# A change to a kernel

A Trainium2 kernel in raw Bass. Each change is traced through the code before it is run; then its result is given, and at the end why.

## The inputs

From the reference program:

~~~python
kernel_name = 'mk_gps_d2_gnn_r8_1495c2'
~~~

The reference program's inputs, by name, type and shape:

~~~text
x: float32 [6250, 256]
src: int32 [200000]
dst: int32 [200000]
edge_type_8: int32 [200000]
node_type_4: int32 [6250]
L0_gnn_k_linears: float32 [4, 256, 256]
L0_gnn_q_linears: float32 [4, 256, 256]
L0_gnn_v_linears: float32 [4, 256, 256]
L0_gnn_a_linears: float32 [4, 256, 256]
L0_gnn_relation_att: float32 [8, 4, 64, 64]
L0_gnn_relation_msg: float32 [8, 4, 64, 64]
L0_gnn_relation_pri: float32 [8, 4]
L0_gnn_skip: float32 [4]
L0_mix_Wqkv: float32 [1536, 256]
L0_mix_Wout: float32 [256, 512]
L0_mix_bout: float32 [256]
L0_ffn_attention_mask: float32 [8, 1, 1, 512]
L0_ffn_wr: float32 [256, 1]
L0_ffn_br: float32 [1]
L0_ffn_w1: float32 [256, 1024]
L0_ffn_b1: float32 [1024]
L0_ffn_w2: float32 [1024, 256]
L0_ffn_b2: float32 [256]
L1_gnn_W1: float32 [256, 64]
L1_gnn_b1: float32 [64]
L1_gnn_g1: float32 [64]
L1_gnn_be1: float32 [64]
L1_gnn_W2: float32 [64, 2]
L1_gnn_b2: float32 [2]
L1_gnn_g2: float32 [2]
L1_gnn_be2: float32 [2]
L1_gnn_Wd: float32 [2, 256]
L1_gnn_bd: float32 [256]
L1_mix_w_norm1: float32 [256]
L1_mix_w_qkv: float32 [256, 768]
L1_mix_w_out: float32 [256, 256]
L1_mix_b_out: float32 [256]
L1_mix_w_norm2: float32 [256]
L1_ffn_Wr: float32 [256, 8]
L1_ffn_br: float32 [8]
L1_ffn_W1: float32 [8, 256, 256]
L1_ffn_b1: float32 [8, 256]
L1_ffn_g1: float32 [8, 256]
L1_ffn_be1: float32 [8, 256]
L1_ffn_m1: float32 [8, 256]
L1_ffn_v1: float32 [8, 256]
L1_ffn_W2: float32 [8, 256, 256]
L1_ffn_b2: float32 [8, 256]
L1_ffn_g2: float32 [8, 256]
L1_ffn_be2: float32 [8, 256]
L1_ffn_m2: float32 [8, 256]
L1_ffn_v2: float32 [8, 256]
L1_ffn_Wo: float32 [8, 256, 256]
L1_ffn_bo: float32 [8, 256]
~~~

## The kernel

This version passes the check below. Parts that the changes do not touch are left out, as marked.

~~~python
from contextlib import ExitStack
import numpy as np
import concourse.bass as bass
from concourse import mybir
F32 = mybir.dt.float32
I32 = mybir.dt.int32
BF16 = mybir.dt.bfloat16
U32 = mybir.dt.uint32
ALU = mybir.AluOpType
ACT = mybir.ActivationFunctionType
AX = mybir.AxisListType
P = 128
# ... lines 13 to 15 left out
NT = 50
# ... lines 17 to 21 left out
G = 8
# ... lines 23 to 28 left out
CW = C_V + D
NS = 52
FAR = 1 << 20
HOTS = G * P + G * NT
# ... lines 33 to 40 left out
        self.eng, self.sem, self.n, self.base = eng, sem, 0, 0
# ... lines 42 to 63 left out
def wait_count(eng, sem, count):
    if not (isinstance(count, int) and count <= 0):
        eng.wait_ge(sem, count)
# ... lines 67 to 73 left out
def index_tables(nc, sem, bank, c, dram, src, dst, etype, ntype):
    with ExitStack() as ctx:
# ... lines 76 to 127 left out
        ready, gathered, turned, copied, stored = (sem(x) for x in (
# ... lines 129 to 133 left out
        def _(sp):
# ... lines 135 to 165 left out
            sp.wait_ge(copied, RB)
# ... lines 167 to 174 left out
        def _(v):
# ... lines 176 to 184 left out
            ch.done(v.tensor_scalar(node[:], c["iota"][:, 0:NT], fifty[:], None, ALU.add))
# ... lines 186 to 199 left out
            ch.done(v.tensor_scalar(kind_f[:], c["iota"][0:1, 0:NS], first_tile[0:1, 1:2], None, ALU.is_ge))
            ch.link(v.scalar_tensor_tensor(base[:], first_tile[:], float(P), bank[4][:, 0:4], ALU.mult, ALU.add))
            ch.done(v.scalar_tensor_tensor(kind_f[:], c["iota"][0:1, 0:NS], first_tile[0:1, 2:3], kind_f[:], ALU.is_ge, ALU.add))
            ch.link(v.tensor_tensor(rank[:], rank[:], base[:].unsqueeze(2).broadcast_to([P, 4, NT]), ALU.add))
            ch.done(v.scalar_tensor_tensor(kind_f[:], c["iota"][0:1, 0:NS], first_tile[0:1, 3:4], kind_f[:], ALU.is_ge, ALU.add))
# ... lines 205 to 212 left out
            ch.done(v.tensor_tensor(tile_hot, c["iota"][:, 0:NS].unsqueeze(1).broadcast_to([P, NT, NS]),
                                    at_of[:, 1, :].unsqueeze(2).broadcast_to([P, NT, NS]), ALU.is_equal))
            ch.done(v.tensor_tensor(place_hot, c["iota"][:].unsqueeze(1).broadcast_to([P, NT, P]),
# ... lines 216 to 230 left out
            ch.done(v.tensor_scalar(edge_of[:], c["iota"][:, 0:NB - 1].unsqueeze(1).broadcast_to([P, RB, NB - 1]),
# ... lines 232 to 300 left out
            for b in range(RB):
# ... lines 302 to 310 left out
                v.tensor_copy(tile_f[:, 0:1], slot[:]).then_inc(copied, 1)
# ... lines 312 to 328 left out
        def _(t):
# ... lines 330 to 342 left out
            for b in range(RB):
                if b >= 2:
                    t.wait_ge(copied, b - 1)
# ... lines 346 to 348 left out
def constants(nc, sb, sem):
    ident = sb("ident", [P, P])
    iota_i = sb("iota_i", [P, P], I32)
    iota = sb("iota", [P, P])
# ... lines 353 to 359 left out
    with nc.Block() as block:
        @block.gpsimd
        def _(g):
            g.memset(ident[:], 0.0).then_inc(made, 1)
            g.iota(iota_i[:], pattern=[[1, P]], base=0, channel_multiplier=0).then_inc(made, 1)
            g.iota(pcol_i[:], pattern=[[0, 1]], base=0, channel_multiplier=1).then_inc(made, 1)
            g.iota(tile_no_i[:], pattern=[[P, RB]], base=0, channel_multiplier=1).then_inc(made, 1)
# ... lines 367 to 370 left out
        def _(v):
            v.wait_ge(made, 4)
            v.tensor_copy(iota[:], iota_i[:]).then_inc(ready, 1)
# ... lines 374 to 377 left out
    return dict(ident=ident, iota=iota, pcol=pcol, tile_no=tile_no, ones=ones, zero=zero, ready=ready, n=6)
# ... lines 379 to 381 left out
def node_tables(nc, sem, psum, bank, c, dram, x_in, w, wqkv, wout, wmix):
    INNER = MH * DK
    with ExitStack() as ctx:
# ... lines 385 to 612 left out
        def _(a):
# ... lines 614 to 617 left out
            def weights_of(j):
                t_ = a.value_load(kinds[0:1, j:j + 1], min_val=0, max_val=3)
                wait_count(a, kv_made, j - 1)
                a.activation(wsl[:, j % 2], wkv[:, :, bass.ds(t_, 1), :].rearrange("p k t d -> p k (t d)"), ACT.Copy
                             ).then_inc(picked, 1)
            def take_half(j, half):
# ... lines 624 to 629 left out
                a.activation((km, vm)[half][:, j % 2], y, ACT.Copy).then_inc(halves_taken, 1)
# ... lines 631 to 634 left out
            def take_q(j):
# ... lines 636 to 638 left out
                a.activation(q[:, j % 2, :], bank[0][:, D:2 * D], ACT.Copy).then_inc(q_taken, 1)
            def high(j, n):
# ... lines 641 to 644 left out
                a.activation(tab[:, j % 2, :, kind * D + cc * P + DK:kind * D + cc * P + P],
                             bank[3 + n % 2 * 2].rearrange("p (r n) -> p r n", r=R), ACT.Copy).then_inc(high_taken, 1)
# ... lines 647 to 742 left out
PACK = G // 2
BITS = 6
def blocks_of(eng, packed, k):
    word = eng.value_load(packed[0:1, bass.ds(k, 1)], min_val=0, max_val=2 ** (PACK * BITS) - 1)
    return [((word >> (n * BITS)) & (2 ** BITS - 1)).with_bounds(min_val=0, max_val=NB - 1) for n in range(PACK)]
def pack_blocks(v, ch, blocks, packed_f, packed):
    four = blocks[:].rearrange("p (m n) -> p m n", n=PACK)
    ch.link(v.tensor_copy(packed_f[:], four[:, :, PACK - 1]))
    for n in range(PACK - 2, -1, -1):
        ch.link(v.scalar_tensor_tensor(packed_f[:], packed_f[:], float(2 ** BITS), four[:, :, n], ALU.mult, ALU.add))
    ch.link(v.tensor_copy(packed[:], packed_f[:]))
def attention_edges(nc, sem, psum, bank, c, dram):
    CHUNK = 16
    with ExitStack() as ctx:
# ... lines 757 to 773 left out
        step_sums = sbt("step_sums", [P, PACK, CW])
        blocks = step_sums[0:1].rearrange("p m n -> p (m n)")[:, 0:T // 2].bitcast(I32)
        packed_f = step_sums[0:1].rearrange("p m n -> p (m n)")[:, T // 2:T // 2 + T // G]
# ... lines 777 to 793 left out
        def _(sp):
# ... lines 795 to 824 left out
            sp.wait_ge(sum_added, GROUPS * PACK)
# ... lines 826 to 829 left out
        def _(g):
# ... lines 831 to 838 left out
            for i in range(1, ITER):
                for s in range(SLOTS):
                    g.wait_ge(index_ready, i * SLOTS + s + 1)
                    for n in range(G):
                        if n % 2 == 0:
                            g.wait_ge(sum_made, ((i - 1) * SLOTS + s) * PACK + n // 2 + 1)
# ... lines 845 to 847 left out
        def _(v):
            def turn(i, s, scores, rest, adds):
# ... lines 850 to 854 left out
                def add(n):
                    if not adds:
                        return
                    v.wait_ge(sum_copied, ka * PACK + n + 1)
                    if n or not isinstance(ka, int) or ka:
                        v.wait_ge(sum_added, ka * PACK + n)
                    o = acc[:, bass.ds(at[n], 1), :].rearrange("p b n -> p (b n)")
                    v.tensor_tensor(o, o, step_sums[:, n, :], ALU.add).then_inc(sum_added, 1)
# ... lines 863 to 919 left out
        def _(a):
            def copy(i, s):
                k = i * SLOTS + s
                if not isinstance(k, int) or k:
                    a.wait_ge(sum_added, k * PACK)
                    a.wait_ge(carry_stored, k * 16)
                for n in range(PACK):
                    a.wait_ge(sum_made, k * PACK + n + 1)
                    a.activation(step_sums[:, n, :], bank[4 + n % 2][:, 0:CW], ACT.Copy).then_inc(sum_copied, 1)
# ... lines 929 to 933 left out
            def store(i, s):
                k = i * SLOTS + s
                a.wait_ge(sum_copied, k * PACK + PACK)
                a.dma_start(dram["carry"][bass.ds(k * G, G)].rearrange("(m x) n -> x m n", x=2), step_sums[BW:P, :, :]
                            ).then_inc(carry_stored, 16)
            def mark(i, s):
                wait_after(a, scored, i, s)
                a.wait_ge(col_ready, i * SLOTS + s + 1)
                a.activation(kv[:, s, :, KC + C_LAST], col[:, s, 1, :], ACT.Copy).then_inc(marked[s], 1)
                a.activation(kv[:, s, :, KC + C_CNT], c["ones"][:, 0:G], ACT.Copy).then_inc(marked[s], 1)
            def places(i, s):
                k = i * SLOTS + s
                a.wait_ge(col_ready, k + 1)
                wait_count(a, sum_made, k * PACK)
                for n in range(G):
                    a.activation(ohs[:, n, :], c["iota"][:], ACT.Square, bias=col[:, s, 0, n:n + 1], scale=-1.0
# ... lines 950 to 955 left out
            def indices(i, s):
# ... lines 957 to 959 left out
                a.activation(index[:, s, :], in_chunk(k, slice(0, 1)).rearrange("p c g -> p (c g)").bitcast(I32), ACT.Copy
                             ).then_inc(index_ready, 1)
            def columns(i, s):
# ... lines 963 to 966 left out
                a.activation(col[:, s], in_chunk(k, slice(1, 3)), ACT.Copy).then_inc(col_ready, 1)
# ... lines 968 to 977 left out
        def _(t):
# ... lines 979 to 1000 left out
            def total(i, s):
# ... lines 1002 to 1006 left out
                for n in range(G):
                    m = n // 2
                    if n % 2 == 0 and (not isinstance(k, int) or k * PACK + m > 1):
                        t.wait_ge(sum_copied, k * PACK + m - 1)
# ... lines 1011 to 1019 left out
def merge_carried(nc, sem, psum, bank, c, dram):
    with ExitStack() as ctx:
# ... lines 1022 to 1032 left out
        final_p, before = sbt("final_p", [P, 1]), sbt("before", [P, RB])
# ... lines 1034 to 1079 left out
        def _(a):
# ... lines 1081 to 1084 left out
            for b in range(RB):
                a.wait_ge(added, b + 1)
                a.activation(tot[:, b, :], bank[5 + b % 2][:, 0:CW], ACT.Copy).then_inc(kept, 1)
# ... lines 1088 to 1172 left out
def after_attention(nc, sem, psum, bank, c, wmix, w, dram, x_out, dinv):
    with ExitStack() as ctx:
# ... lines 1175 to 1178 left out
        S = 8
# ... lines 1180 to 1238 left out
        def _(a):
            a.wait_ge(w_in, 64)
            a.activation(sg[:], skip[:], ACT.Sigmoid).then_inc(sg_ready, 1)
            for j in range(NS):
                a.wait_ge(turned, j + 1)
                wait_count(a, made, j - S + 1)
                a.activation(aggt[:, j % S].rearrange("p c n -> p (c n)"), bank[j % 4][:, 0:D], ACT.Copy).then_inc(aggt_ready, 1)
# ... lines 1246 to 1315 left out
def layernorm_scores(nc, sem, c, x_dram, base_out, w, score, rs, shift):
    S = 3
    with ExitStack() as ctx:
# ... lines 1319 to 1330 left out
        w_in, eps_ready, iota_made, dve = (sem(f"ls_{n}") for n in ("w_in", "eps", "iota", "dve"))
# ... lines 1332 to 1345 left out
        def _(g):
            g.iota(node_i[:], pattern=[[P, NT]], base=0, channel_multiplier=1).then_inc(iota_made, 1)
# ... lines 1348 to 1397 left out
def routed_ffn(nc, sem, psum, bank, c, w, score, rs, shift, x_in, x_out):
# ... lines 1399 to 1402 left out
    with ExitStack() as ctx:
# ... lines 1404 to 1415 left out
        before, tot, upto = sbt("before", [P, NT]), sbt("tot", [P, NT]), sbt("upto", [P, NT])
# ... lines 1417 to 1444 left out
        def _(g):
            g.affine_select(out=tri[:], in_=c["ones"][:], compare_op=ALU.is_gt, fill=0.0, base=0, pattern=[[1, P]],
                            channel_multiplier=-1).then_inc(tri_made, 1)
            g.iota(node_i[:], pattern=[[P, NT]], base=1, channel_multiplier=1).then_inc(iota_made, 1)
# ... lines 1449 to 1517 left out
        def _(a):
            def take(i):
# ... lines 1520 to 1522 left out
                a.activation(xt[:, i % 2, :, 0:cols], bank[6].rearrange("p (c n) -> p c n", c=2)[:, :, 0:cols], ACT.Copy).then_inc(taken, 1)
# ... lines 1524 to 1538 left out
        def _(v):
# ... lines 1540 to 1555 left out
            def search(half):
                for r in range(ROUNDS):
                    q = float(4 ** (ROUNDS - 1 - r))
                    j = half * ROUNDS + r
                    ch.link(v.tensor_scalar(cand[:], c["iota"][:, 1:4], q, low[:], ALU.mult, ALU.add))
# ... lines 1561 to 1601 left out
            for k in range(NT // PIECE):
# ... lines 1603 to 1605 left out
                ch.done(v.tensor_tensor(tile_hot[:, a:b, :], c["iota"][:, 0:FT].unsqueeze(1).broadcast_to([P, PIECE, FT]),
                                        over(at[:, 1, :]), ALU.is_equal))
                ch.done(v.tensor_tensor(place_hot[:, a:b, :], c["iota"][:].unsqueeze(1).broadcast_to([P, PIECE, P]),
# ... lines 1609 to 1664 left out
def layernorm_first_product(nc, sem, bank, c, x_dram, xt, xn_dram, w1, y_dram, y3_dram, dinv, rs1):
    with ExitStack() as ctx:
# ... lines 1667 to 1736 left out
                wait_after(v, sd_ready, i, s)
                v.reciprocal(rs[:, s], sd[:, s]).then_inc(rs_ready[s], 1)
                wait_after(v, rs_ready, i, s)
                wait_after(v, turned, i, s, 2)
                wait_after(v, stored, i, s, 2, per=16)
                wait_after(v, squared, i, s, 2, per=LT)
                for n in range(LT):
                    v.tensor_scalar(xn[:, s, n, :], x[:, s, n, :], mv[:, s, n, 0:1], rs[:, s, n:n + 1],
                                    ALU.subtract, ALU.mult).then_inc(xn_ready[s], 1)
            def take(i, s):
                wait_after(v, turned, i, s)
                first = (i * 2 + s) * LT * P
                for cc in range(2):
                    for n in range(3):
                        w = min(2, LT - 2 * n)
                        v.tensor_copy(xt[:, cc, first + 2 * n * P:first + (2 * n + w) * P].rearrange("p (t n) -> p t n", n=P),
                                      bank[3 * s + n][:, 0:w * D].rearrange("p (t c n) -> p t c n", c=2, n=P)[:, :, cc, :]
                                      ).then_inc(taken[s], 1)
            def take_y(i, s):
                k = i * 2 + s
                wait_after(v, y_made, i, s)
                wait_after(v, y_stored, i, s, 2, per=16)
                wait_after(v, part_less, i, s, 2, per=2)
                v.tensor_tensor(y[:, s], bank[6 + s][:, 0:LT * HID].rearrange("p (t n) -> p t n", n=HID),
                                dinv[:, k * LT:(k + 1) * LT].unsqueeze(2).broadcast_to([P, LT, HID]), ALU.mult
                                ).then_inc(y_ready[s], 1)
            v.memset(eps_rms[:], EPS_RMS).then_inc(eps_ready, 1)
            v.memset(eps[:], EPS_LN).then_inc(eps_ready, 1)
            spelled_out(groups, 2, ((0, normalise), (1, statistics), (-1, take), (-2, take_y)))
            v.wait_ge(rms_ready, 1)
            v.reciprocal(rs1[:], rs1[:]).then_inc(rms_done, 1)
            v.wait_ge(rms_done, 1)
        @block.scalar
        def _(a):
            a.wait_ge(eps_ready, 2)
            def root(i, s):
                wait_after(a, var_ready, i, s, per=LT)
                wait_after(a, rs_ready, i, s, 2)
                a.activation(sd[:, s, :], mv[:, s, :, 1], ACT.Sqrt, bias=eps[:]).then_inc(sd_ready[s], 1)
            def squares(i, s):
                k = i * 2 + s
                for n in range(LT):
                    wait_after(a, xn_ready, i, s, per=LT, less=LT - 1 - n)
                    if k or n >= 2:
                        m = k * LT + n - 2
                        wait_count(a, squared[m // LT % 2], m // LT // 2 * LT + m % LT + 1)
                    a.activation(junk[:, (k * LT + n) % 2, :], xn[:, s, n, :], ACT.Square,
                                 accum_out=ss[:, k * LT + n:k * LT + n + 1]).then_inc(squared[s], 1)
            def take_parts(i, s):
                wait_after(a, y_ready, i, s)
                wait_after(a, y3_stored, i, s, 2, per=16)
                a.activation(y3[:, s, :, 0, :], y[:, s], ACT.Copy).then_inc(part_taken[s], 1)
                for n in range(2):
                    wait_after(a, part_less, i, s, per=2, less=1 - n)
                    a.activation(y3[:, s, :, n + 1, :], less[:, s, n], ACT.Copy).then_inc(part_taken[s], 1)
            spelled_out(groups, 2, ((0, root), (-1, squares), (-3, take_parts)))
            for s in range(2):
                a.wait_ge(squared[s], groups // 2 * LT)
            a.activation(rs1[:], ss[:], ACT.Sqrt, bias=eps_rms[:], scale=1.0 / D).then_inc(rms_ready, 1)
        @block.tensor
        def _(t):
            t.wait_ge(w_in, 16)
            def turn(i, s):
                wait_after(t, taken, i, s, 2, per=6)
                for n in range(LT):
                    wait_after(t, xn_ready, i, s, per=LT, less=LT - 1 - n)
                    for cc in range(2):
                        ins = t.transpose(bank[3 * s + n // 2][:, (n % 2) * D + cc * P:(n % 2) * D + (cc + 1) * P],
                                          xn[:, s, n, cc * P:(cc + 1) * P], c["ident"][:])
                ins.then_inc(turned[s], 1)
            def first_product(i, s):
                wait_after(t, taken, i, s, per=6)
                wait_after(t, y_ready, i, s, 2)
                for n in range(LT):
                    k = (i * 2 + s) * LT + n
                    for cc in range(2):
                        ins = t.matmul(bank[6 + s][:, n * HID:(n + 1) * HID], xt[:, cc, k * P:(k + 1) * P], wf[:, cc, :],
                                       start=cc == 0, stop=cc == 1)
                ins.then_inc(y_made[s], 1)
            spelled_out(groups, 2, ((0, turn), (-1, first_product)))
# ... lines 1817 to 1823 stand in the diff
            return ctx.enter_context(nc.sbuf_tensor(f"g1_{nm}", shape, dt))
        def sems(*names):
            return (sem(f"g1_{n}") for n in names)
        def slots(nm):
            return [sem(f"g1_{nm}{s}") for s in range(S)]
        def pair(nm):
            return [sem(f"g1_{nm}{s}") for s in range(2)]
        acc = sbt("acc", [P, NB, W])
        row = sbt("row", [P, S, G, 3 * W], BF16)
        ends = sbt("ends", [P, GROUPS, 2, G])
        index = sbt("index", [P, S, G], I32)
        place = sbt("place", [P, S, G])
        keep = sbt("keep", [P, S, HOTS], BF16)
        tile_i, tile = sbt("tile_i", [P, S, G], I32), sbt("tile", [P, S, G])
        step_sums = sbt("step_sums", [P, S, PACK, W])
        blocks = sbt("blocks", [1, T // 2], I32)
        packed_f, packed = sbt("packed_f", [1, T // G]), sbt("packed", [1, T // G], I32)
        zrow = sbt("zrow", [NP - NB * BW, W])
        wa = sbt("wa", [P, 2, QKV])
        wn = sbt("wn", [P, 2])
        wo = sbt("wo", [P, 2, D])
        vec = sbt("vec", [P, 2, D])
        b_out = sbt("b_out", [1, D])
        node, valid = sbt("node_i", [P, NT], I32), sbt("valid", [P, NT])
        xs = sbt("xs", [P, 2, 2, P])
        z, ez, pz = (sbt(n, [P, 2, 2 * D]) for n in ("z", "ez", "pz"))
        kk, vv = sbt("kk", [P, 2, D]), sbt("vv", [P, 2, D])
        kvd = sbt("kvd", [P, 2, P])
        ksum, kvm = sbt("ksum", [P, D]), sbt("kvm", [P, 2, D])
        x, xn, o = (sbt(n, [P, 4, D]) for n in ("x", "xn", "o"))
        qt = sbt("qt", [P, 2, D])
        t1, h, qz = z[:, :, 0:D], z[:, :, D:2 * D], ez[:, :, D:2 * D]
        junk = vv
        den, ss, sd, eps = sbt("den", [P, 2, MH]), sbt("ss", [P, 2]), sbt("sd", [P, 2]), sbt("eps", [P, 1])
        blocks_in, cleared, added, stored, gate = sems("blocks_in", "cleared", "added", "stored", "gate")
        pack_chain, w_in, chain, iota_made = sems("pack_chain", "w_in", "chain", "iota_made")
        first_ends_in, ends_in, index_ready, place_ready = sems("first_ends_in", "ends_in", "index_ready", "place_ready")
# ... lines 1861 to 1866 stand in the diff
        dens, q_ready, q_turned, qt_ready, mixed, h_ready, ss_ready, sd_ready, roots, biased, partial, scaled, o_ready = sems(
            "dens", "q_ready", "q_turned", "qt_ready", "mixed", "h_ready", "ss_ready", "sd_ready", "roots", "biased",
            "partial", "scaled", "o_ready")
        x_loaded, xn_loaded, o_stored = pair("x_loaded"), pair("xn_loaded"), pair("o_stored")
        block = ctx.enter_context(nc.Block())
        def groups_of(i, s):
            return [(i, 2 * s), (i, 2 * s + 1)]
        def of_tiles(part):
            def turn(i, s):
                if not isinstance(i, int) or i * 4 + s < NT:
                    part(i * 2 + s // 2, s % 2)
            return turn
        def of_pairs(part):
            def turn(i, s):
                if not isinstance(i, int) or i * 4 + s < NT:
                    part(i, s)
            return turn
        def two_tiles(a, i, s):
            return a[bass.ds((i * 4 + s) * P, 2 * P), :].rearrange("(t p) d -> p t d", p=P)
        def run(eng, edges, first, second, between=None, in_pairs=()):
            def placed(parts, first):
                return tuple((ahead, (lambda i, s, part=part: part(i + first, s)) if part in edges else
                              of_pairs(part) if part in in_pairs else of_tiles(part))
                             for ahead, part in parts)
            each_turn(PHASE, 4, placed(first, 0))
            if between is not None:
                between()
            each_turn(PHASE, 4, placed(second, PHASE // 4))
        @block.sync
        def _(sp):
            sp.dma_start(blocks[:], dram["blocks"].rearrange("(m x) -> m x", x=2)[:, 0:1].rearrange("m x -> x m"),
                         allow_slow_non_contiguous=True).then_inc(blocks_in, 16)
            for a, b, landed in ((0, S, first_ends_in), (S, GROUPS, ends_in)):
                sp.dma_start(ends[:, a:b].rearrange("p k c g -> p (k c g)"),
                             dram["ends"][:, a:b].rearrange("p k c g -> p (k c g)")).then_inc(landed, 16)
            sp.dma_start(wa[:], w["w_qkv"].rearrange("(c p) n -> p c n", p=P)).then_inc(w_in, 16)
            sp.dma_start(wn[:], w["w_norm1"].rearrange("(c p) -> p c", p=P), allow_slow_non_contiguous=True).then_inc(w_in, 16)
            sp.dma_start(wo[:], w["w_out"].rearrange("(c p) n -> p c n", p=P)).then_inc(w_in, 16)
            sp.dma_start(b_out[:], w["b_out"].unsqueeze(0)).then_inc(w_in, 16)
            for n, a in enumerate((w["w_norm2"], w["bd"])):
                sp.dma_start(vec[:, n, :], a.unsqueeze(0).broadcast_to([P, D])).then_inc(w_in, 16)
            for i in range(GROUPS // S):
                for m in range(S):
                    sp.wait_ge(hot_made[m], i + 1)
                    sp.wait_ge(tile_hot[m], i + 1)
                    sp.dma_start(dram["hots"][bass.ds(i * S + m, 1)].rearrange("k p n -> (k p) n"), keep[:, m, :]
                                 ).then_inc(hots_stored[m], 16)
            for m in range(S):
                sp.wait_ge(hots_stored[m], GROUPS // S * 16)
            sp.wait_ge(added, GROUPS * PACK)
            sp.wait_ge(cleared, 2)
            for a, b in ((0, 112), (112, BW)):
                sp.dma_start(out[0:NB * BW].rearrange("(b p) n -> p b n", p=BW)[a:b], acc[a:b]).then_inc(stored, 16)
            sp.dma_start(out[NB * BW:NP], zrow[:]).then_inc(stored, 16)
            sp.wait_ge(stored, 48)
        @block.gpsimd
        def _(g):
            def gather(i, m):
                g.wait_ge(index_ready, i * S + m + 1)
                wait_count(g, made[m], i)
                wait_alone(g, gate)
                for n in range(G):
                    g.indirect_dma_start(out=row[:, m, n, :], out_offset=None, in_=table,
                                         in_offset=bass.IndirectOffsetOnAxis(
                                             ap=index[:, m, n:n + 1].bitcast(U32), axis=0)).then_inc(gathered[m], 16)
            g.iota(node[:], pattern=[[P, NT]], base=0, channel_multiplier=1).then_inc(iota_made, 1)
            for i in range(GROUPS // S):
                for m in range(S):
                    gather(i, m)
        @block.tensor
        def _(t):
            def sums(i, s):
# ... lines 1939 to 1951 stand in the diff
            def product(i, s):
                k = i * 2 + s
                wait_count(t, xs_ready, k + 1)
                wait_count(t, z_ready, k - 1)
                wait_count(t, v_ready, k)
                for cc in range(2):
                    t.matmul(bank[4 + 3 * s], xs[:, s, cc, :], wa[:, cc, 0:2 * D], start=cc == 0, stop=cc == 1)
                for cc in range(2):
                    ins = t.matmul(bank[5][:, 0:D], xs[:, s, cc, :], wa[:, cc, 2 * D:3 * D],
                                   start=cc == 0, stop=cc == 1)
                ins.then_inc(projected, 1)
            def add(i, s):
                k = i * 2 + s
                wait_count(t, k_ready, k + 1)
                wait_count(t, v_ready, k + 1)
                for cc in range(2):
                    t.matmul(bank[6][:, cc * P:(cc + 1) * P], vv[:, s, cc * P:(cc + 1) * P],
                             kk[:, s, cc * P:(cc + 1) * P], start=False, stop=False, skip_group_check=True)
                t.matmul(bank[6][:, D:2 * D], c["ones"][:], kk[:, s, :], start=False, stop=False,
                         skip_group_check=True).then_inc(summed, 1)
            def join():
                t.wait_ge(kvd_ready, 1)
                for cc in range(2):
                    ins = t.matmul(bank[5][:, cc * D:(cc + 1) * D], kvd[:, cc, :], wo[:, cc, :], start=True, stop=True)
                ins.then_inc(joined, 1)
                t.wait_ge(kvm_ready, 1)
            def turn(i, s):
                k = i * 2 + s
                wait_count(t, q_ready, k + 1)
                wait_count(t, h_ready, k - 1)
                t.transpose(bank[4 + 3 * s][:, 0:P], qz[:, s, 0:P], c["ident"][:])
                t.transpose(bank[4 + 3 * s][:, P:D], qz[:, s, P:D], c["ident"][:]).then_inc(q_turned, 1)
            def mix(i, s):
                k = i * 2 + s
                wait_count(t, qt_ready, k + 1)
                for cc in range(2):
                    t.matmul(bank[4 + 3 * s][:, D:2 * D], qt[:, s, cc * P:(cc + 1) * P], kvm[:, cc, :],
                             start=cc == 0, stop=False)
                t.matmul(bank[4 + 3 * s][:, D:2 * D], c["ones"][0:1, :], b_out[:], start=False, stop=True
                         ).then_inc(mixed, 1)
            t.wait_ge(w_ready, 3)
            t.matmul(bank[6], c["zero"][:, 0:P], c["zero"][:], start=True, stop=False, skip_group_check=True)
            run(t, (sums,), ((0, sums), (-2, add), (1, product)), ((0, sums), (0, mix), (1, turn)), join)
        @block.scalar
        def _(a):
            def columns_of(k, m):
                a.activation(index[:, m, :], ends[:, bass.ds(k, 1), 0, :].rearrange("p k g -> p (k g)").bitcast(I32), ACT.Copy
# ... lines 1999 to 2004 stand in the diff
            a.wait_ge(ends_in, 16)
            def copy(i, s):
                for ii, m in groups_of(i, s):
                    if not isinstance(ii, int) or ii + 1 < GROUPS // S:
                        a.wait_ge(gathered[m], ii * 16 * G + 16 * G)
                        a.wait_ge(hot_made[m], ii + 1)
# ... lines 2011 to 2017 stand in the diff
                wait_count(a, projected, k - 1)
                a.activation(xs[:, s], xt[:, :, bass.ds(k * P, P)], ACT.Copy).then_inc(xs_ready, 1)
            def exponential(i, s):
                k = i * 2 + s
                wait_count(a, z_ready, k + 1)
                wait_count(a, k_ready, k - 1)
                a.activation(ez[:, s], z[:, s], ACT.Exp).then_inc(exped, 1)
            def load_rows(i, s):
                if s % 2 == 0:
                    wait_count(a, h_ready, i * 4 + s - 2)
                    a.dma_start(xn[:, s:s + 2, :], two_tiles(xn_in, i, s)).then_inc(xn_loaded[s // 2], 16)
            def load_residual(i, s):
                if s % 2 == 0:
                    wait_count(a, o_ready, i * 4 + s - 2)
                    a.dma_start(x[:, s:s + 2, :], two_tiles(x_in, i, s)).then_inc(x_loaded[s // 2], 16)
            def store(i, s):
                if s % 2 == 1:
                    wait_count(a, o_ready, i * 4 + s + 1)
                    a.dma_start(two_tiles(r_out, i, s - 1), o[:, s - 1:s + 1, :]).then_inc(o_stored[s // 2], 16)
            def take(i, s):
                k = i * 2 + s
                wait_count(a, q_turned, k + 1)
                wait_count(a, mixed, k - 1)
                a.activation(qt[:, s], bank[4 + 3 * s][:, 0:D], ACT.Copy).then_inc(qt_ready, 1)
            def squares(i, s):
                k = i * 2 + s
                wait_count(a, h_ready, k + 1)
                wait_count(a, sd_ready, k)
                wait_count(a, o_ready, k - 1)
                a.activation(junk[:, s], h[:, s], ACT.Square, accum_out=ss[:, s:s + 1]).then_inc(ss_ready, 1)
                wait_count(a, ss_ready, k + 1)
                a.activation(sd[:, s:s + 1], ss[:, s:s + 1], ACT.Sqrt, bias=eps[:], scale=1.0 / D).then_inc(sd_ready, 1)
            run(a, (copy,), ((0, copy), (2, columns), (0, exponential)),
                ((-1, squares), (-2, store), (0, load_residual), (1, load_rows), (0, copy), (1, take)),
                in_pairs=(load_rows, load_residual, store))
            for s in range(2):
                a.wait_ge(o_stored[s], (NI + 1 - s) // 2 * 16)
        @block.vector
        def _(v):
            ch = Chain(v, chain)
            v.memset(acc[:], 0.0).then_inc(cleared, 1)
            v.memset(zrow[:], 0.0).then_inc(cleared, 1)
            v.wait_ge(blocks_in, 16)
            pack_blocks(v, Chain(v, pack_chain), blocks, packed_f, packed)
            ch.done(v.memset(eps[:], EPS_RMS))
            v.wait_ge(w_in, 16 * 6)
            for cc in range(2):
                v.tensor_scalar(wa[:, cc, :], wa[:, cc, :], wn[:, cc:cc + 1], None, ALU.mult).then_inc(w_ready, 1)
            v.wait_ge(iota_made, 1)
            ch.link(v.tensor_copy(valid[:], node[:]))
# ... lines 2068 to 2073 stand in the diff
                    v.wait_ge(index_ready, k + 1)
                    v.tensor_scalar(tile_i[:, m, :], index[:, m, :], 7, None, ALU.logical_shift_right).then_inc(tiled, 1)
                    v.wait_ge(place_ready, k + 1)
# ... lines 2077 to 2089 stand in the diff
                    k = ii * S + m
                    at = blocks_of(v, packed, k)
                    v.wait_ge(copied[m], ii + 1)
                    for n in range(PACK):
                        wait_count(v, added, k * PACK + n)
                        o_ = acc[:, bass.ds(at[n], 1), :].rearrange("p b n -> p (b n)")
                        v.tensor_tensor(o_, o_, step_sums[:, m, n, :], ALU.add).then_inc(added, 1)
            def scale(i, s):
                k = i * 2 + s
                wait_count(v, projected, k + 1)
                wait_count(v, both, 2 * k - 2)
                wait_count(v, summed, k - 1)
                r = rs1[:, bass.ds(k, 1)]
                v.tensor_scalar(z[:, s], bank[4 + 3 * s], r, None, ALU.mult).then_inc(z_ready, 1)
                v.tensor_scalar(vv[:, s], bank[5][:, 0:D], r, None, ALU.mult).then_inc(v_ready, 1)
            def keys(i, s):
                k = i * 2 + s
                v.tensor_scalar(pz[:, s], z[:, s], 0.0, None, ALU.max).then_inc(pos, 1)
                wait_count(v, pos, k + 1)
                wait_count(v, exped, k + 1)
                v.scalar_tensor_tensor(kk[:, s], ez[:, s, D:2 * D], 1.0, pz[:, s, D:2 * D], ALU.min, ALU.add
                                       ).then_inc(both, 1)
                v.scalar_tensor_tensor(xt[:, :, bass.ds(k * P, P)], ez[:, s, 0:D].rearrange("p (c n) -> p c n", c=2), 1.0,
                                       pz[:, s, 0:D].rearrange("p (c n) -> p c n", c=2), ALU.min, ALU.add).then_inc(both, 1)
                wait_count(v, both, 2 * k + 2)
                v.tensor_scalar(kk[:, s], kk[:, s], valid[:, bass.ds(k, 1)], None, ALU.mult).then_inc(k_ready, 1)
            def join():
                v.wait_ge(summed, NT)
                ch.done(v.tensor_copy(ksum[:], bank[6][:, D:2 * D]))
                ch.link(v.memset(kvd[:], 0.0))
                for b in range(4):
                    a_, b_ = b * HD1, (b + 1) * HD1
                    ch.done(v.tensor_copy(kvd[a_:b_, :, a_:b_],
                                          bank[6][:, 0:D].rearrange("p (c n) -> p c n", c=2)[a_:b_, :, a_:b_]))
                ch.settle()
                v.tensor_copy(junk[:, 1, 0:1], eps[:]).then_inc(kvd_ready, 1)
                v.wait_ge(joined, 1)
                v.tensor_copy(kvm[:].rearrange("p c n -> p (c n)"), bank[5]).then_inc(kvm_ready, 1)
            def denominators(i, s):
                k = i * 2 + s
                qk = xt[:, :, bass.ds(k * P, P)]
                v.tensor_tensor(t1[:, s].rearrange("p (c n) -> p c n", c=2), qk, ksum[:].rearrange("p (c n) -> p c n", c=2), ALU.mult
                                ).then_inc(dens, 1)
                wait_count(v, dens, k * 4 + 1)
                v.tensor_reduce(den[:, s, :], t1[:, s].rearrange("p (h d) -> p h d", h=MH), AX.X, ALU.add).then_inc(dens, 1)
                wait_count(v, dens, k * 4 + 2)
                v.tensor_scalar(den[:, s, :], den[:, s, :], EPS_RMS, None, ALU.add).then_inc(dens, 1)
                wait_count(v, dens, k * 4 + 3)
                v.reciprocal(den[:, s, :], den[:, s, :]).then_inc(dens, 1)
                wait_count(v, dens, k * 4 + 4)
                wait_count(v, q_turned, k - 1)
                v.tensor_tensor(qz[:, s].rearrange("p (c h d) -> p c h d", c=2, h=MH // 2), qk.rearrange("p c (h d) -> p c h d", h=MH // 2),
                                den[:, s, :].rearrange("p (c h) -> p c h", c=2).unsqueeze(3).broadcast_to([P, 2, MH // 2, HD1]), ALU.mult
                                ).then_inc(q_ready, 1)
            def residual(i, s):
                k, b = i * 4 + s, s % 2
                wait_count(v, mixed, k + 1)
                v.wait_ge(xn_loaded[s // 2], i * 16 + 16)
                v.tensor_tensor(h[:, b], xn[:, s], bank[4 + 3 * b][:, D:2 * D], ALU.add).then_inc(h_ready, 1)
            def finish(i, s):
                k, b = i * 4 + s, s % 2
                v.wait_ge(x_loaded[s // 2], i * 16 + 16)
                wait_count(v, o_stored[s // 2], i * 16)
                v.tensor_tensor(o[:, s], x[:, s], vec[:, 1, :], ALU.add).then_inc(scaled, 1)
                wait_count(v, sd_ready, k + 1)
                v.reciprocal(sd[:, b:b + 1], sd[:, b:b + 1]).then_inc(roots, 1)
                wait_count(v, scaled, 3 * k + 1)
                v.tensor_tensor(o[:, s], o[:, s], h[:, b], ALU.add).then_inc(scaled, 1)
                wait_count(v, roots, k + 1)
                v.scalar_tensor_tensor(pz[:, b, 0:D], h[:, b], sd[:, b:b + 1], vec[:, 0, :], ALU.mult, ALU.mult
                                       ).then_inc(scaled, 1)
                wait_count(v, scaled, 3 * k + 3)
                v.tensor_tensor(o[:, s], o[:, s], pz[:, b, 0:D], ALU.add).then_inc(o_ready, 1)
            run(v, (front, back), ((0, scale), (-1, keys), (1, front), (0, back)),
                ((2, denominators), (1, front), (-1, finish), (0, back), (0, residual)), join,
                in_pairs=(finish, residual))
def gcn_norm(nc, sem, psum, bank, c, name, W, sums_in, own, dinv, w, relu, w_next, out):
    with ExitStack() as ctx:
        def sbt(nm, shape, dt=F32):
            return ctx.enter_context(nc.sbuf_tensor(f"{name}_{nm}", shape, dt))
# ... lines 2170 to 2192 left out
        def _(g):
            g.iota(node[:], pattern=[[P, NT]], base=0, channel_multiplier=1).then_inc(iota_made, 1)
# ... lines 2195 to 2242 left out
def layernorm_with_graph(nc, sem, name, bank, c, r_dram, zn, w_graph, xt, x_out, w, ew):
    with ExitStack() as ctx:
# ... lines 2245 to 2351 left out
        def _(a):
# ... lines 2353 to 2364 left out
            def take(i, s):
                wait_after(a, turned, i, s)
                first = (i * 2 + s) * LT * P
                for cc in range(2):
                    for n in range(3):
                        w = min(2, LT - 2 * n)
                        a.activation(xt[:, cc, first + 2 * n * P:first + (2 * n + w) * P].rearrange("p (t n) -> p t n", n=P),
                                     bank[3 * s + n][:, 0:w * D].rearrange("p (t c n) -> p t c n", c=2, n=P)[:, :, cc, :],
                                     ACT.Copy).then_inc(taken[s], 1)
# ... lines 2374 to 2408 left out
def gcn_edges_narrow(nc, sem, psum, bank, c, dram, zt, sums):
    W = 2
    S = 4
# ... lines 2412 to 2418 left out
    with ExitStack() as ctx:
# ... lines 2420 to 2460 left out
        def _(sp):
# ... lines 2462 to 2469 left out
            def keep(m):
# ... lines 2471 to 2487 left out
            for k in range(GROUPS):
# ... lines 2489 to 2491 left out
                if k % PER == PER - 1 and k >= 2 * PER:
                    keep(k // PER - 2)
                if k % CHUNK == CHUNK - 1 and k >= 2 * CHUNK:
                    bring_back(k // CHUNK - 2)
            keep(EVICTIONS - 2)
            keep(EVICTIONS - 1)
# ... lines 2498 to 2507 left out
        def _(a):
            def evict(m):
# ... lines 2510 to 2512 left out
                a.activation(out[:, m % 2, :], bank[4 + m % 2], ACT.Copy).then_inc(evicted, 1)
# ... lines 2514 to 2543 left out
        def _(v):
# ... lines 2545 to 2577 left out
            for k in range(GROUPS):
# ... lines 2579 to 2582 left out
                if k == 8:
                    v.wait_ge(blocks_in, 16)
                    ch.link(v.tensor_copy(blk[:], blk_i[:]))
                    ch.link(v.tensor_tensor(block_hot[:], c["iota"][:, 0:NB].unsqueeze(1).broadcast_to([P, RB, NB]),
# ... lines 2587 to 2767 left out
    def sem(name):
        taken.append(nc.alloc_semaphore(name=name))
        return taken[-1]
# ... lines 2771 to 2798 left out
        psum = ctx.enter_context(nc.psum_tensor("psum", [P, 8, 512], F32))
        bank = [psum[:, b, :] for b in range(8)]
# ... lines 2801 to 2825 left out
        ew.update(bo=sb("experts_bo", [P, NE, D]), affine=sb("experts_affine", [P, 2, 2, 2 * NE]), br=sb("experts_br", [P, NE]))
# ... lines 2827 to 2843 left out
~~~

## The check

Each version is built for the chip and then run in the instruction-level simulator with its race detector on. The run must end, and the outputs must be finite and agree with the reference within bounds. A version can fail by a data race, a semaphore race, a deadlock, NaN or inf, wrong values, a read of memory that it has not written, or a refusal by the build. The simulator fills memory that was never written with NaN and refuses most reads of bytes that still belong to an earlier tile.

## Change 1, to the kernel above

~~~diff
--- before.py
+++ after.py
@@ -1817,7 +1817,7 @@
 def gcn_edges_and_mix1(nc, sem, psum, bank, c, dram, table, out, xt, w, xn_in, x_in, r_out, rs1):
     W = HID
     S = 8
-    SUMS = 4
+    SUMS = 3
     PHASE = GROUPS // 4
     with ExitStack() as ctx:
         def sbt(nm, shape, dt=F32):
@@ -1861,6 +1861,8 @@
         gathered, hot_made, made, copied = (slots(n) for n in ("gathered", "hot_made", "made", "copied"))
         tile_hot, hots_stored = (slots(n) for n in ("tile_hot", "hots_stored"))
         tiled = sem("g1_tiled")
+        numbers_ready = sem("g1_numbers_ready")
+        numbers = bank[SUMS][:, 0:P]
         w_ready, xs_ready, projected, z_ready, v_ready, exped, pos, both, k_ready, summed = sems(
             "w_ready", "xs_ready", "projected", "z_ready", "v_ready", "exped", "pos", "both", "k_ready", "summed")
         kvd_ready, joined, kvm_ready = sems("kvd_ready", "joined", "kvm_ready")
@@ -1939,13 +1941,12 @@
                 for ii, m in groups_of(i, s):
                     t.wait_ge(hot_made[m], ii + 1)
                     t.wait_ge(gathered[m], ii * 16 * G + 16 * G)
-                    if m >= SUMS:
-                        t.wait_ge(copied[m - SUMS], ii + 1)
-                    else:
-                        wait_count(t, copied[m + SUMS], ii)
+                    k = ii * S + m
+                    if k >= SUMS:
+                        t.wait_ge(copied[(k - SUMS) % S], (k - SUMS) // S + 1)
                     for n in range(G):
                         for x in range(3):
-                            ins = t.matmul(bank[m % SUMS][:, n // 2 * W:(n // 2 + 1) * W], keep[:, m, n * P:(n + 1) * P],
+                            ins = t.matmul(bank[k % SUMS][:, n // 2 * W:(n // 2 + 1) * W], keep[:, m, n * P:(n + 1) * P],
                                            row[:, m, n, x * W:(x + 1) * W],
                                            start=n % 2 == 0 and x == 0, stop=n % 2 == 1 and x == 2)
                     ins.then_inc(made[m], 1)
@@ -1999,6 +2000,7 @@
                              ).then_inc(index_ready, 1)
                 a.activation(place[:, m, :], ends[:, bass.ds(k, 1), 1, :].rearrange("p k g -> p (k g)"), ACT.Copy
                              ).then_inc(place_ready, 1)
+            a.activation(numbers, c["iota"][:], ACT.Copy).then_inc(numbers_ready, 1)
             a.wait_ge(first_ends_in, 16)
             for m in range(S):
                 columns_of(m, m)
@@ -2011,7 +2013,7 @@
                         columns_of((ii + 1) * S + m, m)
                     a.wait_ge(made[m], ii + 1)
                     wait_count(a, added, ((ii - 1) * S + m + 1) * PACK)
-                    a.activation(step_sums[:, m].rearrange("p g n -> p (g n)"), bank[m % SUMS][:, 0:PACK * W], ACT.Copy
+                    a.activation(step_sums[:, m].rearrange("p g n -> p (g n)"), bank[(ii * S + m) % SUMS][:, 0:PACK * W], ACT.Copy
                                  ).then_inc(copied[m], 1)
             def columns(i, s):
                 k = i * 2 + s
@@ -2068,6 +2070,7 @@
             ch.link(v.tensor_scalar(valid[:], valid[:], float(N), None, ALU.is_lt))
             v.wait_ge(cleared, 2)
             v.tensor_copy(junk[:, 0, 0:1], eps[:]).then_inc(w_ready, 1)
+            v.wait_ge(numbers_ready, 1)
             def front(i, s):
                 for ii, m in groups_of(i, s):
                     k = ii * S + m
@@ -2077,13 +2080,13 @@
                     wait_count(v, made[m], ii)
                     wait_count(v, hots_stored[m], ii * 16)
                     v.tensor_tensor(keep[:, m, 0:G * P].rearrange("p (g n) -> p g n", n=P),
-                                    c["iota"][:].unsqueeze(1).broadcast_to([P, G, P]),
+                                    numbers.unsqueeze(1).broadcast_to([P, G, P]),
                                     place[:, m, :].unsqueeze(2).broadcast_to([P, G, P]), ALU.is_equal).then_inc(hot_made[m], 1)
                     v.wait_ge(tiled, 2 * k + 1)
                     v.tensor_copy(tile[:, m, :], tile_i[:, m, :]).then_inc(tiled, 1)
                     v.wait_ge(tiled, 2 * k + 2)
                     v.tensor_tensor(keep[:, m, G * P:HOTS].rearrange("p (g t) -> p g t", t=NT),
-                                    c["iota"][:, 0:NT].unsqueeze(1).broadcast_to([P, G, NT]),
+                                    numbers[:, 0:NT].unsqueeze(1).broadcast_to([P, G, NT]),
                                     tile[:, m, :].unsqueeze(2).broadcast_to([P, G, NT]), ALU.is_equal).then_inc(tile_hot[m], 1)
             def back(i, s):
                 for ii, m in groups_of(i, s):
~~~

### Trace

1. The hunks in order.
   - `SUMS` goes from 4 to 3, so the group sums use PSUM banks 0 to 2.
   - New semaphore `g1_numbers_ready`, and `numbers = bank[SUMS][:, 0:P]`, which is bank 3, columns 0 to 127.
   - TensorE `sums`: `k = ii*S+m`, wait on `copied[(k-3)%8]` when k >= 3, output bank `k % 3`.
   - ScalarE: one added activation copying `c["iota"]` to `numbers`.
   - ScalarE `copy`: source bank `(ii*S+m) % 3`.
   - VectorE: added `wait_ge(numbers_ready, 1)` before `front` is defined.
   - VectorE `front`: both hot compares read `numbers` in place of `c["iota"]`.

2. Bank map. Is bank 3 used by anything else in this block? The printed PSUM users are `bank[4 + 3 * s]` (4 and 7), `bank[5]` for v and `join`, and `bank[6]` for the running kv sums. The group sums use `k % 3`, hence 0, 1, 2. Nothing writes bank 3 after the ScalarE copy. The start matmul of each sum clears bits only in its own 2 KiB bank, so `numbers` stays intact.

3. Ring index. k=0,1,2: banks 0,1,2, no wait. k=3 (ii=0, m=3): bank 0, waits `copied[0] >= 1`, the copy of k=0. k=7: bank 1, waits `copied[4] >= 1`, the copy of k=4, also bank 1. k=8 (ii=1, m=0): bank 2, waits `copied[5] >= 1`, the copy of k=5 in bank 2. k=11 (ii=1, m=3): bank 2, waits `copied[0] >= 2`, the copy of k=8. A middle one, k=100 (ii=12, m=4): bank 1, waits `copied[1] >= 13`, the copy of k=97, bank 1. The last group follows the same formula. S=8 is not a multiple of 3, and the code goes by k rather than m on both engines, so writer and reader name the same bank. `copy` waits `made[m] >= ii+1`, incremented by the last matmul of that very group.

4. Can k be a run-time value, which could not index the Python lists `bank` and `copied`? The code keeps `isinstance(ii, int)` guards, which raises the suspicion. The body of `each_turn` is left out. Its call is `each_turn(PHASE, 4, placed(first, 0))`, with neither an engine nor `nc` passed, although `run` holds `eng`; a hardware loop would have no engine to be built on. The sync and gpsimd streams of this block are plain `range` loops, and the sync one still writes `bass.ds(i * S + m, 1)`. The printed evidence favours integers, with some doubt remaining. With an integer, `bank[k % SUMS]` is ordinary indexing.

5. Does the shorter ring close a wait cycle in the first phase? At turn t, TensorE writes groups 2t and 2t+1. These need copies 2t-3 (turn t-2) and 2t-2 (first group of turn t-1). `copy(t-1)` needs `made` of group 2t-2, issued in TensorE turn t-1; `gathered` and `hot_made` of its group; and `added` for eight groups back, which is `back(t-5)`. Before it ScalarE passes `columns(t)`, needing `projected >= t-1`, so `product(t-2)` from TensorE turn t-3; and `exponential(t-2)`, needing `scale(t-2)`, whose `product(t-2)` is equally early. `scale(t-1)`, ahead of `front(t)` on VectorE, needs `summed >= t-2`, which is `add(t-3)` in TensorE turn t-1. Every need lies before TensorE turn t, so this closes.

6. The same in the second phase. Before `copy(t-1)`, ScalarE passes `squares(t-2)`, needing `residual(t-2)`, hence `mix(t-2)` in TensorE turn t-2. `store(t-3)` needs `finish(t-3)`, VectorE turn t-2, which needs `squares(t-3)`, ScalarE turn t-2. `load_rows(t)` needs `h_ready` of at most t-2. `take(t-1)` needs `turn(t-1)`, in TensorE turn t-2. VectorE `denominators(t+1)`, ahead of `front(t)`, needs `q_turned >= t`, which is `turn(t-1)` again. No need reaches TensorE turn t.

7. The phase seam. The first two groups of phase two need copies from the last turns of phase one, and ScalarE runs no `between` part, so it drains those copies before its second prologue. `take(0)` there needs `turn(0)`, which TensorE issues after `join`. TensorE's `join` needs `kvd_ready` from VectorE, whose phase one needs copies ScalarE has already reached. There is no loop here.

8. `numbers`: who writes before the first read? The only write is the ScalarE activation, with the increment on that instruction. VectorE executes `v.wait_ge(numbers_ready, 1)` after the setup operations and before `run(v, ...)`, which issues every `front`. ScalarE issues the copy before its first wait in this block, so VectorE cannot block it. One increment, one wait, one count: no semaphore race.

9. The ScalarE source: is `c["iota"]` written and ordered? It is made by VectorE in the `constants` block. This block already takes `xt` on ScalarE, written by VectorE in an earlier block, without any local wait, so ordering at block ends is in use. Attention also reads `c["iota"]` on ScalarE.

10. Former users of bank 3. The preceding product phase transposes into `bank[3*s+n//2]`, s=1, n=0 and 1, and VectorE reads it in `take`. TensorE's `first_product` waits `taken` for each group, the last included, so those reads completed before TensorE left that block. At the end here, sync waits `hot_made[m]` and `tile_hot[m]` for every trip, so all VectorE reads of `numbers` are complete before a later block reuses bank 3.

11. Operand legality. The Trainium skill's PSUM page allows ScalarE a 4-byte write, and this one is fp32. It allows a VectorE instruction at most one PSUM tensor input: `numbers` is in PSUM, `place` and `tile` are in SBUF, and the output `keep` is SBUF bf16. The widths are 128 and 50 columns, inside the written 128. Values 0 to 127 copied in fp32 are exact, so the comparisons give the same hots.

12. Bank collisions. VectorE reads bank 3 while TensorE writes 0 to 2 and 4 to 7 and ScalarE reads 0 to 2, 4 and 7. The PSUM page counts collisions by bank and quadrant; no other engine touches bank 3 after the ordered write. One further semaphore is added; the total is not printed in full.

13. Weighing. The riskiest access is VectorE's repeated read of bank 3, closed by `numbers_ready` and by the `k % SUMS` map that keeps sums in 0 to 2. The ring waits match their banks at every trip tested, and the tighter ring makes no cycle. Remaining doubts are the unseen `each_turn` and the semaphore total. The forecast is that the version should pass.

Verdict before the run: it passes the check (chance of passing: 88 in 100).

### Result

The version passed the check. It also gave the right result on a Trainium2 chip.

## Why change 1 passed

A near version failed with a data race:

~~~text
PsumBankConflict: PSUM bank conflict (core 0): PE WRITE(psum) and the earlier DVE READ(psum) both use PSUM bank 3, partitions 0-31, and nothing orders them: the earlier instruction is DVE instruction #4386 and engine PE is only synchronized with DVE instructions through #4362.
Prior Instruction I-82491 : DVE TensorTensor wait:S[g1_tiled]>=12 out=[dt.bfloat16@g1_keep_set+8144:[[11392, 128], [1, 400]]] in=[dt.float32@psum_set+1792:[[4096, 128], [0, 8], [1, 50]], dt.float32@g1_tile_set+40:[[64, 128], [1, 8], [0, 50]]] op=AluOpType.is_equal  update:S[g1_tile_hot5]++1
[cut]
~~~

From that version to this one:

~~~diff
--- before.py
+++ after.py
@@ -1818,5 +1818,5 @@
     W = HID
     S = 8
-    SUMS = 4
+    SUMS = 3
     PHASE = GROUPS // 4
     with ExitStack() as ctx:
@@ -1863,5 +1863,5 @@
         tiled = sem("g1_tiled")
         numbers_ready = sem("g1_numbers_ready")
-        numbers = bank[SUMS - 1][:, PACK * W:PACK * W + P]
+        numbers = bank[SUMS][:, 0:P]
         w_ready, xs_ready, projected, z_ready, v_ready, exped, pos, both, k_ready, summed = sems(
             "w_ready", "xs_ready", "projected", "z_ready", "v_ready", "exped", "pos", "both", "k_ready", "summed")
@@ -1942,11 +1942,10 @@
                     t.wait_ge(hot_made[m], ii + 1)
                     t.wait_ge(gathered[m], ii * 16 * G + 16 * G)
-                    if m >= SUMS:
-                        t.wait_ge(copied[m - SUMS], ii + 1)
-                    else:
-                        wait_count(t, copied[m + SUMS], ii)
+                    k = ii * S + m
+                    if k >= SUMS:
+                        t.wait_ge(copied[(k - SUMS) % S], (k - SUMS) // S + 1)
                     for n in range(G):
                         for x in range(3):
-                            ins = t.matmul(bank[m % SUMS][:, n // 2 * W:(n // 2 + 1) * W], keep[:, m, n * P:(n + 1) * P],
+                            ins = t.matmul(bank[k % SUMS][:, n // 2 * W:(n // 2 + 1) * W], keep[:, m, n * P:(n + 1) * P],
                                            row[:, m, n, x * W:(x + 1) * W],
                                            start=n % 2 == 0 and x == 0, stop=n % 2 == 1 and x == 2)
@@ -2015,5 +2014,5 @@
                     a.wait_ge(made[m], ii + 1)
                     wait_count(a, added, ((ii - 1) * S + m + 1) * PACK)
-                    a.activation(step_sums[:, m].rearrange("p g n -> p (g n)"), bank[m % SUMS][:, 0:PACK * W], ACT.Copy
+                    a.activation(step_sums[:, m].rearrange("p g n -> p (g n)"), bank[(ii * S + m) % SUMS][:, 0:PACK * W], ACT.Copy
                                  ).then_inc(copied[m], 1)
             def columns(i, s):
~~~

The place most likely to break is VectorE reading `numbers` from PSUM while TensorE writes group sums. It holds because `SUMS = 3` and `bank[k % SUMS]` keep sums in banks 0 to 2, and `numbers = bank[SUMS][:, 0:P]` is alone in bank 3. The one write there is ordered by `v.wait_ge(numbers_ready, 1)`.

The near version had `SUMS = 4` and `numbers = bank[SUMS - 1][:, PACK * W:PACK * W + P]`, so sums of m = 3 and 7 shared bank 3 with the iota. Its message names DVE #4386, a read at `psum_set+1792`, 256 elements past bank 3's start at 1536, updating `g1_tile_hot5`. Its `wait:S[g1_tiled]>=12` gives 2k + 2 = 12, so k = 5. The PE write is likely the sums of k = 3: `t.wait_ge(hot_made[m], ii + 1)` orders TensorE only behind its own group's place compare, not later reads.

Disjoint columns do not help. The message and the PSUM page both count by bank and 32-partition quadrant.

The ring also had to follow k: with three banks, k = 8 goes to bank 2 and waits `copied[5]` at 1, the copy of k = 5 from bank 2; `copy` uses the same index. The near version on a chip: not run.

The trace in hindsight. Steps 2 and 12 decided it: bank 3 holds only `numbers`. Step 3 closes the ring, and its counts for k = 3, 7, 8, 11 and 100 recompute correctly. The turn offsets in steps 5 and 6 hold too. 

Step 4 inferred integer indices from call shapes, because the body of `each_turn` is left out. Step 10 took `layernorm_first_product` as the preceding PSUM user, though the order of the calls is left out. The pass settles, for this build, that the list indexing works, that the semaphore total fits and that the simulator finds no deadlock or race. The chip run adds a right result there.

To carry over. When a constant that VectorE reads throughout a loop moves into PSUM, check that no unordered TensorE write targets that bank, whatever the columns. If the ring shrinks to free the bank, check that output bank, source bank and reuse wait all follow the same group count.
